# A change to a kernel

A Trainium2 kernel in raw Bass. Each change is traced through the code before it is run; then its result is given, and at the end why.

## The inputs

From the reference program:

~~~python
kernel_name = 'mk_decoder_postln_d1_seqx_r8_b4d205'
~~~

The reference program's inputs, by name, type and shape:

~~~text
x: float32 [32, 64, 128]
ctx_1024: float32 [32, 64, 128]
L0_attn_Wqkv: float32 [384, 128]
L0_attn_Wout: float32 [128, 128]
L0_xattn_Wq: float32 [128, 128]
L0_xattn_bq: float32 [128]
L0_xattn_Wk: float32 [128, 128]
L0_xattn_bk: float32 [128]
L0_xattn_Wv: float32 [128, 128]
L0_xattn_bv: float32 [128]
L0_xattn_Wo: float32 [128, 128]
L0_xattn_bo: float32 [128]
L0_ffn_Wr: float32 [128, 8]
L0_ffn_W1: float32 [8, 128, 512]
L0_ffn_b1: float32 [8, 512]
L0_ffn_W2: float32 [8, 512, 128]
L0_ffn_b2: float32 [8, 128]
~~~

## The kernel

This version passes the check below. Parts that the changes do not touch are left out, as marked.

~~~python
from contextlib import ExitStack
import concourse.bass as bass
from concourse import mybir
import numpy as np
F32 = mybir.dt.float32
ALU = mybir.AluOpType
ACT = mybir.ActivationFunctionType
AX = mybir.AxisListType
P = 128
BATCH, SEQ, D = 32, 64, 128
PAIRS = BATCH // 2
HEADS, DH = 16, 8
SCALE = 1.0 / float(np.sqrt(DH))
SOFTMAX_EPS = 1e-6
CLIP_FLOOR = float(np.exp(-50.0))
LN_EPS = 1e-5
E = 8
FF = 512
FJ = FF // P
TOPK = 2
CAP = int(SEQ / E * 1.25)
PSLOT = 2 * CAP
ESLOT = PAIRS * PSLOT
DSLOT = E * PSLOT
BSLOT = E * CAP
A, B = 0, 1
def need(eng, sem, count):
    if isinstance(count, int) and count <= 0:
        return
    eng.wait_ge(sem, count)
def capped(n):
    return min(n, PAIRS) if isinstance(n, int) else n
def peeled(eng, count, body, first=1):
    for m in range(first):
        body(m)
    with eng.Fori(first, count) as m:
        body(m)
# ... lines 38 to 45 stand in the diff
        run(i)
    for i in range(PAIRS, PAIRS + 3):
        run(i)
def decoder_kernel(nc, t_in, out):
    with ExitStack() as ctx:
        def sb(name, shape):
            return ctx.enter_context(nc.sbuf_tensor(name, shape, F32))
        def sem(name):
            return ctx.enter_context(nc.semaphore(name))
        def sem2(name):
            return [sem(name + "_self"), sem(name + "_cross")]
        xT = sb("xT", [P, PAIRS * P])
        cT = sb("cT", [P, PAIRS * P])
        xnat = sb("xnat", [P, PAIRS, D])
        x1b_all = sb("x1b_all", [P, PAIRS, D])
        x2_all = sb("x2_all", [P, PAIRS, D])
        logits = sb("logits", [P, PAIRS, E])
        ident = sb("ident", [P, P])
        hmask = sb("hmask", [P, 4, SEQ])
        before = sb("before", [P, P])
        rank = sb("rank", [P, E])
        slotno = sb("slotno", [P, PSLOT])
# ... lines 68 to 75 stand in the diff
        bv_cols = sb("bv_cols", [P, P])
        bo_all = sb("bo_all", [P, D])
        wr = sb("wr", [P, E])
        b1 = sb("b1", [P, E, FJ])
        b2 = sb("b2", [P, E])
        mhalf = sb("mhalf", [P, 1])
        xs = [sb(f"xs{n}", [P, 2, 2, SEQ]) for n in (A, B)]
# ... lines 83 to 96 stand in the diff
        VE = [sb(f"VE{n}", [P, 1]) for n in (A, B)]
        RS = [sb(f"RS{n}", [P, 1]) for n in (A, B)]
        XN = [sb(f"XN{n}", [P, D]) for n in (A, B)]
        x2T = sb("x2T", [P, P])
        rmax = sb("rmax", [P, PAIRS])
# ... lines 102 to 110 left out
        x2s = [sb(f"x2s{n}", [P, D]) for n in range(2)]
# ... lines 112 to 114 left out
        w2 = [sb(f"w2_{n}", [P, FJ, D]) for n in range(2)]
        HT = [sb(f"HT{n}", [P, FJ, ESLOT]) for n in range(2)]
        yg_in = [sb(f"yg_in{n}", [P, 4, BSLOT]) for n in range(2)]
        yg = [sb(f"yg{n}", [P, 4, P]) for n in range(2)]
        res = [sb(f"res{n}", [P, D]) for n in range(2)]
        bank = [ctx.enter_context(nc.psum_tensor(f"bank{n}", [P, 512], F32)) for n in range(8)]
        S_bank = [bank[0], bank[1]]
        PT_bank = [bank[2], bank[3]]
        QV_bank = bank[4]
        K_bank = bank[5]
        O_bank = bank[6]
# ... lines 126 to 140 stand in the diff
        ye_done = [sem("ye_done0"), sem("ye_done1")]
        h_done, h_ready_act, h_ready_dve = sem("h_done"), sem("h_ready_act"), sem("h_ready_dve")
        y_ready = [sem("yexp_ready0"), sem("yexp_ready1")]
        x2s_ready = [sem("x2s_ready0"), sem("x2s_ready1")]
        d_done = [sem("d_done0"), sem("d_done1")]
        buf_ready = [sem("buf_ready0"), sem("buf_ready1")]
        ygin_ready = [sem("ygin_ready0"), sem("ygin_ready1")]
        ygt_done = [sem("ygt_done0"), sem("ygt_done1")]
        yg_ready = [sem("yg_ready0"), sem("yg_ready1")]
        c_done = [sem("c_done0"), sem("c_done1")]
        fr_ready, fst, fmv = [sem("fr0"), sem("fr1")], [sem("fst0"), sem("fst1")], [sem("fmv0"), sem("fmv1")]
        fve, frs, res_ready = [sem("fve0"), sem("fve1")], [sem("frs0"), sem("frs1")], [sem("res0"), sem("res1")]
        router, rz_ready, rexp_ready = sem("router"), sem("rz_ready"), sem("rexp_ready")
        chosen_ready, pos_done, disp_ready, gdisp_ready = sem("chosen_ready"), sem("pos_done"), sem("disp_ready"), sem("gdisp_ready")
# ... lines 155 to 161 stand in the diff
            def load(dst, name, s, view=None):
                src = t_in[name] if view is None else view
                sp.dma_start(dst, src).then_inc(s, 16)
                return 1
            half = PAIRS * P // 8
            n = load(xT[:, 0:half], "xT", first_in, t_in["xT"][:, 0:half])
            n += load(wq[A][:], "wq_self", first_in) + load(wk[A][:], "wk_self", first_in)
# ... lines 169 to 179 stand in the diff
            def weights(e, k):
                sp.dma_start(w1[k][:], t_in["w1"][bass.ds(e, 1)].rearrange("o c f -> c (o f)")).then_inc(w_in[k], 16)
                sp.dma_start(w2[k][:], t_in["w2"][bass.ds(e, 1)].rearrange("o (j p) c -> p (o j) c", p=P)).then_inc(w_in[k], 16)
            weights(0, 0)
# ... lines 184 to 188 left out
            with sp.Fori(0, PAIRS // 2) as m:
                for k in range(2):
                    sp.wait_ge(res_ready[k], m + 1)
                    sp.dma_start(out[bass.ds(2 * m + k, 1)].rearrange("o t c -> t (o c)"), res[k][:]).then_inc(out_done, 16)
            sp.wait_ge(out_done, 16 * PAIRS)
        @block.gpsimd
        def _(pool):
            for n in (A, B):
                nc.gpsimd.memset(QZ[n][:], 0.0)
                nc.gpsimd.memset(VB[n][:], 0.0)
# ... lines 199 to 210 stand in the diff
                need(pool, k_done[n], u)
                src = xt_view[n][:, bass.ds(u, 1)].rearrange("p o b k -> p (o b) k")
                nc.gpsimd.tensor_copy(xs[n][:], src.unsqueeze(2).broadcast_to([P, 2, 2, SEQ])).then_inc(xs_ready[n], 1)
# ... lines 214 to 235 stand in the diff
                nc.gpsimd.tensor_copy(x2s[k][:], x2_all[:, bass.ds(p, 1)].rearrange("p o c -> p (o c)"))\
                    .then_inc(x2s_ready[k], 1)
            for k in range(2):
                copy_x2(k, k)
# ... lines 240 to 248 left out
            def copy_yg(p, k):
                d = yg_in[k][:].rearrange("p n (e s) -> p n e s", s=CAP)
                for b in range(2):
                    nc.gpsimd.tensor_copy(d[:, b], yv[:, bass.ds(p, 1), b].rearrange("p o e s -> p (o e) s"))
                    last = nc.gpsimd.tensor_copy(d[:, 2 + b], gv[:, bass.ds(p, 1), b].rearrange("p o e s -> p (o e) s"))
                last.then_inc(ygin_ready[k], 1)
# ... lines 255 to 267 left out
        def _(act):
            def spread_queries(n, u):
                need(act, qv_done[n], u + 1)
                need(act, s_done[n], 2 * u)
                for g in range(4):
                    r = slice(32 * g, 32 * g + 32)
                    src = QV_bank[r, 0:P].rearrange("p (b q) -> p b q", b=2)
                    if n == A:
                        last = nc.scalar.activation(QZ[n][r, :, g], src, ACT.Copy)
                    else:
                        last = nc.scalar.activation(QZ[n][r, :, g], src, ACT.Identity, bias=bias[r, 0:1])
# ... lines 279 to 303 stand in the diff
                    need(act, qv_done[B], u)
                    nc.scalar.activation(x1T[:].rearrange("p b q -> p (b q)"), Y_bank[:, P:2 * P], ACT.Copy)\
                        .then_inc(xt_ready[n], 1)
                else:
                    need(act, lg_done, u)
                    nc.scalar.activation(x2T[:], Y_bank[:, P:2 * P], ACT.Copy).then_inc(xt_ready[n], 1)
            def keep_logits(u):
                need(act, lg_done, u + 1)
                nc.scalar.activation(logits[:, bass.ds(u, 1)].rearrange("p o e -> p (o e)"), Y_bank[:, 2 * P:2 * P + E],
# ... lines 313 to 343 stand in the diff
            bufv = buf[:].rearrange("p e (u s) -> p u e s", s=PSLOT)
            with act.Fori(0, PAIRS // 2) as m:
                act.wait_ge(d_done[0], m + 1)
                nc.scalar.activation(bufv[:, bass.ds(2 * m, 1)].rearrange("p o e s -> p (o e) s"),
                                     bank[0][:, 0:DSLOT].rearrange("p (e s) -> p e s", s=PSLOT), ACT.Copy).then_inc(buf_ready[0], 1)
            def hidden(e, k, j, m):
                act.wait_ge(h_done, FJ * e + j + 1)
                if not isinstance(m, int) or m > 0:
                    act.wait_ge(ye_done[k], m)
                nc.scalar.activation(HT[k][:, j], bank[j][:, 0:ESLOT], ACT.Relu,
                                     bias=b1[:, bass.ds(e, 1), j]).then_inc(h_ready_act, 1)
            def experts(m):
                for k in range(2):
# ... lines 357 to 362 left out
                    nc.scalar.activation(yexp[:, bass.ds(2 * m, 1)].rearrange("p o s -> p (o s)"), bank[4][:, 0:ESLOT],
                                         ACT.Identity, bias=b2[:, bass.ds(2 * m, 1)]).then_inc(y_ready[0], 1)
# ... lines 365 to 367 left out
            def keep_turned(m):
                for k in range(2):
                    act.wait_ge(ygt_done[k], m + 1)
                    need(act, c_done[k], m)
                    nc.scalar.activation(yg[k][0:BSLOT].rearrange("p n c -> p (n c)"), bank[k][0:BSLOT, :], ACT.Copy)\
                        .then_inc(yg_ready[k], 1)
            peeled(act, PAIRS // 2, keep_turned)
        @block.tensor
        def _(pe):
# ... lines 377 to 405 stand in the diff
                need(pe, km_ready[n], u + 1)
                need(pe, z_ready[n], 2 * u + b)
                for gp in range(2):
                    last = mm(S_bank[n][:, 256 * gp:256 * gp + 256], QZ[n][:, b, 2 * gp:2 * gp + 2], KM[n][:, b],
# ... lines 410 to 416 stand in the diff
                last.then_inc(t_done[n], 1)
# ... lines 418 to 525 stand in the diff
            pe.wait_ge(bo_ready, 1)
            pipeline(pe, iteration)
            pe.wait_ge(chosen_ready, 1)
            mm(bank[6][:, 0:PAIRS * E], before[:], chosen[:].rearrange("p u e -> p (u e)"), start=True, stop=True)\
                .then_inc(pos_done, 1)
            pe.wait_ge(disp_ready, 1)
            def dispatch(m):
                for k in range(2):
                    need(pe, x2s_ready[k], m + 1)
                    need(pe, buf_ready[k], m)
                    mm(bank[k][:, 0:DSLOT], x2s[k][:], disp[:, bass.ds(2 * m + k, 1)].rearrange("p o e s -> p (o e s)"),
# ... lines 537 to 547 left out
            def down(e, k, m):
# ... lines 549 to 552 left out
                for j in range(FJ):
                    last = mm(bank[4 + k][:, 0:ESLOT], w2[k][:, j], HT[k][:, j], start=(j == 0), stop=(j == FJ - 1))
                last.then_inc(ye_done[k], 1)
# ... lines 556 to 567 left out
            def turn_pair(k, m):
# ... lines 569 to 571 left out
                for n in range(4):
                    last = nc.tensor.transpose(bank[k][0:BSLOT, P * n:P * n + P], yg_in[k][:, n], ident[:])
                last.then_inc(ygt_done[k], 1)
            def combine(k, m):
                pe.wait_ge(yg_ready[k], m + 1)
                need(pe, fr_ready[k], m)
                for b in range(2):
                    last = mm(bank[6 + k][:, 0:D], yg[k][0:BSLOT, 2 + b], yg[k][0:BSLOT, b], start=(b == 0), stop=(b == 1))
                last.then_inc(c_done[k], 1)
# ... lines 581 to 592 left out
        def _(dve):
            V = nc.vector
            def mask_keys(n, u):
                need(dve, k_done[n], u + 1)
                need(dve, s_done[n], 2 * u)
                src = K_bank[:, 0:P].rearrange("p (b k) -> p b k", b=2)
                if n == A:
                    V.tensor_tensor(KM[n][:], src.unsqueeze(2).broadcast_to([P, 2, 4, SEQ]), headed(hmask[:], 2), ALU.mult)\
                        .then_inc(km_ready[n], 1)
                else:
                    for b in range(2):
                        last = V.scalar_tensor_tensor(KM[n][:, b], headed(src[:, b], 4), bias[:, 1:2], hmask[:],
                                                      ALU.add, ALU.mult)
                    last.then_inc(km_ready[n], 1)
            def row_max(n, u, b):
                need(dve, s_done[n], 2 * u + b + 1)
                V.tensor_reduce(MX[n][:, b], S_bank[n][:].rearrange("p (h k) -> p h k", k=SEQ), AX.X, ALU.max)\
                    .then_inc(mx_ready[n], 1)
            def less_max(n, u, b):
                need(dve, mx_ready[n], 2 * u + b + 1)
# ... lines 613 to 639 stand in the diff
                    x = xnat[:, bass.ds(u, 1)]
                else:
                    need(dve, x1b_ready, u + 1)
                    x = x1b_all[:, bass.ds(u, 1)]
                V.tensor_tensor(R[n][:], Y_bank[:, 0:D], x.rearrange("p o c -> p (o c)"), ALU.add).then_inc(r_ready[n], 1)
                need(dve, r_ready[n], u + 1)
                V.bn_stats(ST[n][:], R[n][:]).then_inc(st_ready[n], 1)
                dve.wait_ge(rest_in, 16 * REST)
                need(dve, st_ready[n], u + 1)
                V.bn_aggr(MV[n][:], ST[n][:]).then_inc(mv_ready[n], 1)
                need(dve, mv_ready[n], u + 1)
                V.tensor_scalar(VE[n][:], MV[n][:, 1:2], LN_EPS, None, ALU.add).then_inc(ve_ready[n], 1)
            def layer_norm(n, u):
                need(dve, rs_ready[n], u + 1)
                need(dve, xt_done[n], u)
                need(dve, x1b_ready if n == A else x2_kept, u)
                V.tensor_scalar(XN[n][:], R[n][:], MV[n][:, 0:1], RS[n][:], ALU.subtract, ALU.mult)\
                    .then_inc(xn_ready[n], 1)
# ... lines 658 to 696 stand in the diff
                count[0] += 1
                ins.then_inc(router, 1)
                dve.wait_ge(router, count[0])
            wide = lambda t: t[:].unsqueeze(2).broadcast_to([P, PAIRS, E])
            dve.wait_ge(lg_ready, PAIRS)
            then(V.tensor_reduce(rmax[:], logits[:], AX.X, ALU.max))
            V.tensor_tensor(rz[:], logits[:], wide(rmax), ALU.subtract).then_inc(rz_ready, 1)
            dve.wait_ge(rexp_ready, 1)
            then(V.tensor_reduce(rmax[:], prob[:], AX.X, ALU.add))
            then(V.reciprocal(rmax[:], rmax[:]))
            then(V.tensor_tensor(prob[:], prob[:], wide(rmax), ALU.mult))
            left = prob
            for k in range(TOPK):
                then(V.tensor_reduce(rmax[:], left[:], AX.X, ALU.max))
                then(V.tensor_tensor(cand[:], left[:], wide(rmax), ALU.is_equal))
                then(V.tensor_tensor(cand[:], cand[:], headed(rank[:], PAIRS), ALU.mult))
# ... lines 713 to 718 left out
            V.tensor_tensor(chosen[:], pick[0][:], pick[1][:], ALU.add).then_inc(chosen_ready, 1)
# ... lines 720 to 724 left out
            V.tensor_tensor(disp[:].rearrange("p u e s -> p (u e) s"), headed(slotno[:], PAIRS * E),
                            flat(place).unsqueeze(2).broadcast_to([P, PAIRS * E, PSLOT]), ALU.is_equal).then_inc(disp_ready, 1)
# ... lines 727 to 732 left out
            V.tensor_tensor(gdisp[:].rearrange("p u e s -> p (u e) s"), disp[:].rearrange("p u e s -> p (u e) s"),
                            flat(gate).unsqueeze(2).broadcast_to([P, PAIRS * E, PSLOT]), ALU.mult).then_inc(gdisp_ready, 1)
# ... lines 735 to 745 left out
            def odd_result(m):
                dve.wait_ge(ye_done[1], m + 1)
                V.tensor_scalar(yexp[:, bass.ds(2 * m + 1, 1)].rearrange("p o s -> p (o s)"), bank[5][:, 0:ESLOT],
                                b2[:, bass.ds(2 * m + 1, 1)], None, ALU.add).then_inc(y_ready[1], 1)
# ... lines 750 to 753 left out
            def sum_stats(k, m):
                dve.wait_ge(c_done[k], m + 1)
                need(dve, res_ready[k], m)
                V.tensor_tensor(R[k][:], bank[6 + k][:, 0:D], x2_all[:, bass.ds(2 * m + k, 1)].rearrange("p o c -> p (o c)"),
                                ALU.add).then_inc(fr_ready[k], 1)
                dve.wait_ge(fr_ready[k], m + 1)
                V.bn_stats(ST[k][:], R[k][:]).then_inc(fst[k], 1)
                dve.wait_ge(rest_in, 16 * REST)
                dve.wait_ge(fst[k], m + 1)
                V.bn_aggr(MV[k][:], ST[k][:]).then_inc(fmv[k], 1)
                dve.wait_ge(fmv[k], m + 1)
                V.tensor_scalar(VE[k][:], MV[k][:, 1:2], LN_EPS, None, ALU.add).then_inc(fve[k], 1)
            def finish(m):
                for k in range(2):
                    sum_stats(k, m)
                for k in range(2):
                    dve.wait_ge(frs[k], m + 1)
                    need(dve, out_done, 32 * m)
                    V.tensor_scalar(res[k][:], R[k][:], MV[k][:, 0:1], RS[k][:], ALU.subtract, ALU.mult)\
                        .then_inc(res_ready[k], 1)
            peeled(dve, PAIRS // 2, finish)
FIRST = 6
REST = 17
def kernel(x, ctx_1024, L0_attn_Wqkv, L0_attn_Wout, L0_xattn_Wq, L0_xattn_bq, L0_xattn_Wk, L0_xattn_bk, L0_xattn_Wv,
           L0_xattn_bv, L0_xattn_Wo, L0_xattn_bo, L0_ffn_Wr, L0_ffn_W1, L0_ffn_b1, L0_ffn_W2, L0_ffn_b2):
# ... lines 779 to 787 stand in the diff
    tok, batch = row % SEQ, row // SEQ
    hh = (row // DH) % 4
    f = np.float32
    slot = np.where(batch[:, None, None] == np.arange(2)[None, :, None], np.arange(CAP)[None, None, :], -2)
    arrays = {
        "xT": c(x.reshape(PAIRS * P, D).T),
# ... lines 794 to 803 stand in the diff
        "w1": c(np.asarray(L0_ffn_W1)), "w2": c(np.asarray(L0_ffn_W2)),
        "b1": c(np.asarray(L0_ffn_b1).reshape(E, FJ, P).transpose(2, 0, 1)),
# ... lines 806 to 811 stand in the diff
    }
    nc = bacc.Bacc("TRN2", target_bir_lowering=False, num_devices=1)
    t_in = {k: nc.dram_tensor(f"in_{k}", v.shape, F32, kind="ExternalInput").ap() for k, v in arrays.items()}
    out = nc.dram_tensor("out", (PAIRS, P, D), F32, kind="ExternalOutput").ap()
    decoder_kernel(nc, t_in, out)
    r = run_bass_kernel_spmd(nc, [{f"in_{k}": v for k, v in arrays.items()}], core_ids=[0])
    return r.results[0]["out"].reshape(BATCH, SEQ, D)
~~~

## The check

Each version is built for the chip and then run in the instruction-level simulator with its race detector on. The run must end, and the outputs must be finite and agree with the reference within bounds. A version can fail by a data race, a semaphore race, a deadlock, NaN or inf, wrong values, a read of memory that it has not written, or a refusal by the build. The simulator fills memory that was never written with NaN and refuses most reads of bytes that still belong to an earlier tile.

## Change 1, to the kernel above

~~~diff
--- before.py
+++ after.py
@@ -38,8 +38,7 @@
 def pipeline(eng, iteration):
     def run(i):
         live = lambda u: not isinstance(u, int) or 0 <= u < PAIRS
-        units = (i, i - 2, i - 1, i - 3)
-        iteration(*[u if live(u) else None for u in units])
+        iteration(*[u if live(u) else None for u in (i, i - 1, i - 2, i - 3)])
     for i in range(4):
         run(i)
     with eng.Fori(4, PAIRS) as i:
@@ -68,8 +67,8 @@
         wq = [sb("wq_self", [P, D]), sb("wq_cross", [P, D])]
         wk = [sb("wk_self", [P, D]), sb("wk_cross", [P, D])]
         wv = [sb("wv_self", [P, D]), sb("wv_cross", [P, D])]
-        wo = [sb("wo_self", [P, 2, D]), sb("wo_cross", [P, 2, D])]
-        wo_full = sb("wo_full", [P, D])
+        wo = [sb("wo_self", [P, D]), sb("wo_cross", [P, D])]
+        ones_sel = sb("ones_sel", [P, 2, 32])
         bias = sb("bias", [P, 4])
         bo_row = sb("bo_row", [1, D])
         ones_row = sb("ones_row", [1, P])
@@ -83,14 +82,13 @@
         x1T = sb("x1T", [P, 2, SEQ])
         QZ = [sb(f"QZ{n}", [P, 2, 4, SEQ]) for n in (A, B)]
         KM = [sb(f"KM{n}", [P, 2, 4, SEQ]) for n in (A, B)]
-        VB = [sb(f"VB{n}", [P, 2, 2, 2, 2, 18]) for n in (A, B)]
+        VB = [sb(f"VB{n}", [P, 8, 96]) for n in (A, B)]
         MX = [sb(f"MX{n}", [P, 2, 8]) for n in (A, B)]
         PZ = [sb(f"PZ{n}", [P, 2, 8, SEQ]) for n in (A, B)]
         PT = [sb(f"PT{n}", [P, 2, 4, P]) for n in (A, B)]
-        DEN = [sb(f"DEN{n}", [P, 8, 2]) for n in (A, B)]
-        REC = [sb(f"REC{n}", [P, 8, 2]) for n in (A, B)]
-        ON = [sb(f"ON{n}", [P, 8, 2, 8]) for n in (A, B)]
-        OT = [sb(f"OT{n}", [P, 2, SEQ]) for n in (A, B)]
+        DEN = sb("DEN", [P, P])
+        REC = [sb(f"REC{n}", [P, P]) for n in (A, B)]
+        ON = [sb(f"ON{n}", [P, P]) for n in (A, B)]
         R = [sb(f"R{n}", [P, D]) for n in (A, B)]
         ST = [sb(f"ST{n}", [P, 6]) for n in (A, B)]
         MV = [sb(f"MV{n}", [P, 2]) for n in (A, B)]
@@ -126,15 +124,15 @@
         Y_bank = bank[7]
         first_in, rest_in, out_done = sem("first_in"), sem("rest_in"), sem("out_done")
         w_in = [sem("w_in0"), sem("w_in1")]
-        zero_ready, ones_ready, bv_ready = sem("zero_ready"), sem("ones_ready"), sem("bv_ready")
+        zero_ready, bv_ready = sem("zero_ready"), sem("bv_ready")
         bo_sum, bo_ready = sem("bo_sum"), sem("bo_ready")
         xs_ready = sem2("xs_ready")
         qv_done, k_done = sem2("qv_done"), sem2("k_done")
         qz_ready, vb_ready, km_ready = sem2("qz_ready"), sem2("vb_ready"), sem2("km_ready")
         s_done, mx_ready, z_ready, p_ready = sem2("s_done"), sem2("mx_ready"), sem2("z_ready"), sem2("p_ready")
+        clip_go, clip_ready = [sem("clip_go0"), sem("clip_go1")], sem("clip_ready")
         t_done, pt_ready, pv_done = sem2("t_done"), sem2("pt_ready"), sem2("pv_done")
-        den_ready, rec_ready, on_ready = sem2("den_ready"), sem2("rec_ready"), sem2("on_ready")
-        ot_done, ot_ready, y_done = sem2("ot_done"), sem2("ot_ready"), sem2("y_done")
+        den_ready, rec_ready, on_ready, y_done = sem("den_ready"), sem2("rec_ready"), sem2("on_ready"), sem2("y_done")
         r_ready, st_ready, mv_ready, ve_ready = sem2("r_ready"), sem2("st_ready"), sem2("mv_ready"), sem2("ve_ready")
         rs_ready, xn_ready, xt_done, xt_ready = sem2("rs_ready"), sem2("xn_ready"), sem2("xt_done"), sem2("xt_ready")
         x1b_ready, x2_kept, lg_done, lg_ready = sem("x1b_ready"), sem("x2_kept"), sem("lg_done"), sem("lg_ready")
@@ -155,7 +153,6 @@
         def headed(ap, n):
             return ap.unsqueeze(1).broadcast_to([ap.shape[0], n, *ap.shape[1:]])
         xt_view = [t[:, :].rearrange("p (u b k) -> p u b k", b=2, k=SEQ) for t in (xT, cT)]
-        O_view = O_bank[:, 0:288].rearrange("p (n g h d) -> p n g h d", n=8, g=2, h=2)
         block = ctx.enter_context(nc.Block())
         @block.sync
         def _(sp):
@@ -169,11 +166,11 @@
             n += load(wv[A][:], "wv_self", first_in) + load(hmask[:], "hmask", first_in)
             n += load(ident[:], "ident", first_in)
             assert n == FIRST
-            n = load(wo[A][:], "wo_self", rest_in) + load(xnat[:], "xnat", rest_in)
+            n = load(wo[A][:], "wo_self", rest_in) + load(ones_sel[:], "ones_sel", rest_in) + load(xnat[:], "xnat", rest_in)
             n += load(xT[:, half:], "xT", rest_in, t_in["xT"][:, half:])
             n += load(cT[:], "cT", rest_in)
             for dst, name in ((wq[B], "wq_cross"), (wk[B], "wk_cross"), (wv[B], "wv_cross"), (wo[B], "wo_cross"),
-                              (wo_full, "wo_full"), (bias, "bias"), (bo_row, "bo_row"), (wr, "wr"), (b1, "b1"),
+                              (bias, "bias"), (bo_row, "bo_row"), (wr, "wr"), (b1, "b1"),
                               (b2, "b2"), (before, "before"), (rank, "rank"), (slotno, "slotno")):
                 n += load(dst[:], name, rest_in)
             assert n == REST
@@ -199,12 +196,6 @@
             nc.gpsimd.memset(mhalf[:], -0.5)
             nc.gpsimd.memset(ones_row[:], 1.0).then_inc(zero_ready, 1)
             pool.wait_ge(zero_ready, 1)
-            for hl in range(2):
-                for n in (A, B):
-                    ones = VB[n][:].rearrange("p b g l h (e j) -> p (b g l h) e j", e=2)
-                    last = nc.gpsimd.memset(ones[64 * hl:64 * hl + 64, :, hl, DH:DH + 1], 1.0)
-                last.then_inc(ones_ready, 1)
-                pool.wait_ge(ones_ready, hl + 1)
             pool.wait_ge(rest_in, 16 * REST)
             nc.gpsimd.tensor_copy(bv_cols[:], bias[:, 2:3].broadcast_to([P, P])).then_inc(bv_ready, 1)
             def stage(n, u):
@@ -214,22 +205,36 @@
             def power(n, u):
                 need(pool, ve_ready[n], u + 1)
                 nc.gpsimd.tensor_tensor(RS[n][:], VE[n][:], mhalf[:], ALU.pow).then_inc(rs_ready[n], 1)
-            def iteration(ha, hb, ta, tb):
-                if ha is not None:
-                    stage(A, ha)
-                if hb is not None:
-                    stage(B, hb)
-                if ta is not None:
-                    power(A, ta)
-                    need(pool, bo_ready, 1) if isinstance(ta, int) else None
-                    need(pool, xn_ready[A], ta + 1)
-                    nc.gpsimd.tensor_tensor(x1b_all[:, bass.ds(ta, 1)].rearrange("p o c -> p (o c)"), XN[A][:],
-                                            bo_all[:], ALU.add).then_inc(x1b_ready, 1)
-                if tb is not None:
-                    power(B, tb)
-                    need(pool, xn_ready[B], tb + 1)
-                    nc.gpsimd.tensor_copy(x2_all[:, bass.ds(tb, 1)].rearrange("p o c -> p (o c)"), XN[B][:])\
-                        .then_inc(x2_kept, 1)
+            def clip(u, b):
+                pool.wait_ge(zero_ready, 1)
+                need(pool, clip_go[b], u + 1)
+                half = PZ[A][:, b].rearrange("p h k -> p (h k)")
+                nc.gpsimd.tensor_scalar(half, half, CLIP_FLOOR, None, ALU.max).then_inc(clip_ready, 1)
+            def keep_x1(u):
+                need(pool, xn_ready[A], u + 1)
+                if isinstance(u, int):
+                    pool.wait_ge(bo_ready, 1)
+                nc.gpsimd.tensor_tensor(x1b_all[:, bass.ds(u, 1)].rearrange("p o c -> p (o c)"), XN[A][:],
+                                        bo_all[:], ALU.add).then_inc(x1b_ready, 1)
+            def keep_x2(u):
+                need(pool, xn_ready[B], u + 1)
+                nc.gpsimd.tensor_copy(x2_all[:, bass.ds(u, 1)].rearrange("p o c -> p (o c)"), XN[B][:])\
+                    .then_inc(x2_kept, 1)
+            def iteration(u0, u1, u2, u3):
+                if u2 is not None:
+                    stage(B, u2)
+                    power(A, u2)
+                if u0 is not None:
+                    stage(A, u0)
+                if u1 is not None:
+                    clip(u1, 0)
+                if u2 is not None:
+                    keep_x1(u2)
+                if u1 is not None:
+                    clip(u1, 1)
+                if u3 is not None:
+                    power(B, u3)
+                    keep_x2(u3)
             pipeline(pool, iteration)
             pool.wait_ge(x2_kept, PAIRS)
             def copy_x2(p, k):
@@ -279,25 +284,21 @@
                 last.then_inc(qz_ready[n], 1)
             def spread_values(n, u):
                 need(act, pv_done[n], 2 * u)
-                src = QV_bank[:, P:3 * P].rearrange("p (m h d) -> p m h d", h=2, d=DH)
-                dst = VB[n][:].rearrange("p b g l h (e j) -> p (b g l h) e j", e=2)
+                src = QV_bank[:, P:3 * P].rearrange("p (m g h d) -> p m g h d", g=2, h=2, d=DH)
+                dst = VB[n][:].rearrange("p m (h j) -> p m h j", h=2)
                 for hl in range(2):
                     r = slice(64 * hl, 64 * hl + 64)
-                    last = nc.scalar.activation(dst[r, :, hl, 0:DH], src[r, :, hl], ACT.Copy)
+                    last = nc.scalar.activation(dst[r, :, :, DH * hl:DH * hl + DH], src[r, :, :, hl], ACT.Copy)
                 last.then_inc(vb_ready[n], 1)
             def exponentials(n, u, b):
                 need(act, z_ready[n], 2 * u + b + 1)
-                nc.scalar.activation(PZ[n][:, b], PZ[n][:, b], ACT.Exp, scale=SCALE).then_inc(p_ready[n], 1)
+                nc.scalar.activation(PZ[n][:, b], PZ[n][:, b], ACT.Exp, scale=SCALE)\
+                    .then_inc(clip_go[b] if n == A else p_ready[n], 1)
             def turned_probs(n, u, b):
                 need(act, t_done[n], 2 * u + b + 1)
                 need(act, pv_done[n], 2 * u + b - 1)
                 nc.scalar.activation(PT[n][:, b].rearrange("p m q -> p (m q)"), PT_bank[n][:], ACT.Copy)\
                     .then_inc(pt_ready[n], 1)
-            def turned_heads(n, u):
-                need(act, ot_done[n], u + 1)
-                need(act, y_done[n], u)
-                nc.scalar.activation(OT[n][:].rearrange("p g q -> p (g q)"), K_bank[:, P:2 * P], ACT.Copy)\
-                    .then_inc(ot_ready[n], 1)
             def turned_x(n, u):
                 need(act, xt_done[n], u + 1)
                 if n == A:
@@ -313,31 +314,33 @@
                                      ACT.Copy).then_inc(lg_ready, 1)
             act.wait_ge(first_in, 16 * FIRST)
             act.wait_ge(zero_ready, 1)
-            act.wait_ge(ones_ready, 2)
-            def iteration(ha, hb, ta, tb):
-                if ha is not None:
-                    spread_queries(A, ha)
-                    spread_values(A, ha)
-                if hb is not None:
-                    if isinstance(hb, int) and hb == 0:
+            def iteration(u0, u1, u2, u3):
+                if u1 is not None:
+                    exponentials(A, u1, 0)
+                    exponentials(A, u1, 1)
+                if u2 is not None:
+                    turned_x(A, u2)
+                    if isinstance(u2, int) and u2 == 0:
                         act.wait_ge(rest_in, 16 * REST)
-                    spread_queries(B, hb)
-                    spread_values(B, hb)
-                if ta is not None:
-                    turned_heads(A, ta)
-                if tb is not None:
-                    turned_heads(B, tb)
-                for b in range(2):
-                    if ha is not None:
-                        exponentials(A, ha, b)
-                    if hb is not None:
-                        exponentials(B, hb, b)
-                        turned_probs(B, hb, b)
-                if ta is not None:
-                    turned_x(A, ta)
-                if tb is not None:
-                    turned_x(B, tb)
-                    keep_logits(tb)
+                    spread_queries(B, u2)
+                    spread_values(B, u2)
+                if u1 is not None:
+                    turned_probs(A, u1, 0)
+                if u2 is not None:
+                    exponentials(B, u2, 0)
+                if u1 is not None:
+                    turned_probs(A, u1, 1)
+                if u2 is not None:
+                    exponentials(B, u2, 1)
+                if u0 is not None:
+                    spread_queries(A, u0)
+                    spread_values(A, u0)
+                if u2 is not None:
+                    turned_probs(B, u2, 0)
+                    turned_probs(B, u2, 1)
+                if u3 is not None:
+                    turned_x(B, u3)
+                    keep_logits(u3)
             pipeline(act, iteration)
             act.wait_ge(rz_ready, 1)
             nc.scalar.activation(prob[:], rz[:], ACT.Exp).then_inc(rexp_ready, 1)
@@ -377,29 +380,17 @@
             mm = nc.tensor.matmul
             def project(n, u):
                 need(pe, xs_ready[n], u + 1)
-                if n == A:
-                    need(pe, vb_ready[A], u)
-                    need(pe, vb_ready[B], u - 2)
-                    q_src = xs[A][:, :, 0]
-                else:
-                    need(pe, vb_ready[A], capped(u + 3))
-                    need(pe, vb_ready[B], u)
+                def bank_read(ready):
+                    need(pe, ready[A], u if n == A else capped(u + 2))
+                    need(pe, ready[B], u - 1 if n == A else u)
+                if n == B:
                     need(pe, xt_ready[A], u + 1)
-                    q_src = x1T[:]
-                mm(QV_bank[:, 0:P], wq[n][:], q_src, start=True, stop=True)
+                bank_read(vb_ready)
+                mm(QV_bank[:, 0:P], wq[n][:], xs[A][:, :, 0] if n == A else x1T[:], start=True, stop=True)
                 for b in range(2):
                     last = mm(QV_bank[:, P * (b + 1):P * (b + 2)], xs[n][:, b], wv[n][:], start=True, stop=True)
                 last.then_inc(qv_done[n], 1)
-                if n == A:
-                    need(pe, km_ready[A], u)
-                    need(pe, km_ready[B], u - 2)
-                    need(pe, ot_ready[A], u - 1)
-                    need(pe, ot_ready[B], u - 3)
-                else:
-                    need(pe, km_ready[A], capped(u + 3))
-                    need(pe, km_ready[B], u)
-                    need(pe, ot_ready[A], u + 1)
-                    need(pe, ot_ready[B], u - 1)
+                bank_read(km_ready)
                 mm(K_bank[:, 0:P], wk[n][:], xs[n][:, :, 0], start=True, stop=True).then_inc(k_done[n], 1)
             def scores(n, u, b):
                 need(pe, qz_ready[n], u + 1)
@@ -410,7 +401,7 @@
                               start=True, stop=True)
                 last.then_inc(s_done[n], 1)
             def turn_probs(n, u, b):
-                need(pe, p_ready[n], 2 * u + b + 1)
+                need(pe, clip_ready if n == A else p_ready[B], 2 * u + b + 1)
                 need(pe, pt_ready[n], 2 * u + b)
                 for m in range(4):
                     last = nc.tensor.transpose(PT_bank[n][:, P * m:P * m + P], PZ[n][:, b, 2 * m:2 * m + 2].rearrange("p h k -> p (h k)"), ident[:])
@@ -418,108 +409,73 @@
             def weigh_values(n, u, b):
                 need(pe, pt_ready[n], 2 * u + b + 1)
                 need(pe, vb_ready[n], u + 1)
-                if n == A:
-                    need(pe, on_ready[A], u)
-                    need(pe, on_ready[B], u - 2)
-                else:
-                    need(pe, on_ready[A], capped(u + 3))
-                    need(pe, on_ready[B], u)
-                for gp in range(2):
+                need(pe, on_ready[A], u if n == A else capped(u + 2))
+                need(pe, on_ready[B], u - 1 if n == A else u)
+                for col, sums in ((0, False), (P, True)):
                     for hp in range(2):
-                        c = 36 * (4 * b + 2 * gp + hp)
-                        last = mm(O_bank[:, c:c + 36], PT[n][:, b, 2 * gp + hp], VB[n][:, b, gp, :, hp],
-                                  start=True, stop=True)
+                        for g in range(4):
+                            w = ones_sel[:, hp] if sums else VB[n][:, 4 * b + g, 32 * hp:32 * hp + 32]
+                            q = SEQ * (g % 2)
+                            last = mm(O_bank[32 * g:32 * g + 32, col + SEQ * b:col + SEQ * b + SEQ], w,
+                                      PT[n][:, b, 2 * (g // 2) + hp, q:q + SEQ], start=(hp == 0), stop=(hp == 1))
                 last.then_inc(pv_done[n], 1)
-            def turn_heads(n, u):
+            def project_out(n, u):
                 need(pe, on_ready[n], u + 1)
                 if n == A:
-                    need(pe, km_ready[A], capped(u + 2))
-                    need(pe, km_ready[B], u)
-                    need(pe, ot_ready[A], u)
-                    need(pe, ot_ready[B], u - 2)
-                else:
-                    need(pe, km_ready[A], capped(u + 4))
-                    need(pe, km_ready[B], capped(u + 2))
-                    need(pe, ot_ready[A], capped(u + 3))
-                    need(pe, ot_ready[B], u)
-                nc.tensor.transpose(K_bank[:, P:2 * P], ON[n][:].rearrange("p m h d -> p (m h d)"), ident[:])\
-                    .then_inc(ot_done[n], 1)
-            def project_out(n, u):
-                pe.wait_ge(rest_in, 16 * REST)
-                need(pe, ot_ready[n], u + 1)
-                if n == A:
-                    need(pe, lg_ready, u - 2)
+                    need(pe, lg_ready, u - 1)
                     need(pe, xt_ready[A], u)
                 else:
-                    need(pe, r_ready[A], capped(u + 3))
                     need(pe, xt_ready[A], capped(u + 2))
                     need(pe, lg_ready, u)
-                for b in range(2):
-                    r = slice(64 * b, 64 * b + 64)
-                    for g in range(2):
-                        last = mm(Y_bank[r, 0:D], OT[n][r, g], wo[n][r, g], start=(g == 0), stop=(g == 1))
-                last.then_inc(y_done[n], 1)
+                mm(Y_bank[:, 0:D], ON[n][:], wo[n][:], start=True, stop=True).then_inc(y_done[n], 1)
             def turn_x(n, u):
                 need(pe, xn_ready[n], u + 1)
-                if n == A:
-                    need(pe, r_ready[B], u - 1)
-                    need(pe, lg_ready, u - 2)
-                else:
-                    need(pe, xt_ready[A], capped(u + 3))
                 nc.tensor.transpose(Y_bank[:, P:2 * P], XN[n][:], ident[:]).then_inc(xt_done[n], 1)
             def route(u):
                 need(pe, xt_ready[B], u + 1)
                 mm(Y_bank[:, 2 * P:2 * P + E], x2T[:], wr[:], start=True, stop=True).then_inc(lg_done, 1)
             pe.wait_ge(first_in, 16 * FIRST)
-            def iteration(ha, hb, ta, tb):
-                if ha is not None:
-                    project(A, ha)
-                if hb is not None:
-                    project(B, hb)
-                if ha is not None:
-                    scores(A, ha, 0)
-                if ta is not None:
-                    if isinstance(ta, int) and ta == 0:
-                        pe.wait_ge(rest_in, 16 * REST)
-                    turn_heads(A, ta)
-                if hb is not None:
-                    scores(B, hb, 0)
-                if tb is not None:
-                    turn_heads(B, tb)
-                if ha is not None:
-                    scores(A, ha, 1)
-                if ta is not None:
-                    project_out(A, ta)
-                if ha is not None:
-                    turn_probs(A, ha, 0)
-                if hb is not None:
-                    scores(B, hb, 1)
-                if tb is not None:
-                    project_out(B, tb)
-                if hb is not None:
-                    turn_probs(B, hb, 0)
-                if ha is not None:
-                    weigh_values(A, ha, 0)
-                    turn_probs(A, ha, 1)
-                if ta is not None:
-                    turn_x(A, ta)
-                if hb is not None:
-                    turn_probs(B, hb, 1)
-                if ha is not None:
-                    weigh_values(A, ha, 1)
-                if tb is not None:
-                    turn_x(B, tb)
-                if hb is not None:
-                    weigh_values(B, hb, 0)
-                if tb is not None:
-                    route(tb)
-                if hb is not None:
-                    weigh_values(B, hb, 1)
+            def iteration(u0, u1, u2, u3):
+                if u1 is not None:
+                    scores(A, u1, 0)
+                if u2 is not None:
+                    project_out(A, u2)
+                if u3 is not None:
+                    weigh_values(B, u3, 0)
+                if u1 is not None:
+                    scores(A, u1, 1)
+                if u3 is not None:
+                    weigh_values(B, u3, 1)
+                if u2 is not None:
+                    turn_x(A, u2)
+                    project(B, u2)
+                if u1 is not None:
+                    turn_probs(A, u1, 0)
+                if u2 is not None:
+                    scores(B, u2, 0)
+                if u1 is not None:
+                    turn_probs(A, u1, 1)
+                    weigh_values(A, u1, 0)
+                if u3 is not None:
+                    project_out(B, u3)
+                if u2 is not None:
+                    scores(B, u2, 1)
+                if u1 is not None:
+                    weigh_values(A, u1, 1)
+                if u0 is not None:
+                    project(A, u0)
+                if u3 is not None:
+                    turn_x(B, u3)
+                if u2 is not None:
+                    turn_probs(B, u2, 0)
+                    turn_probs(B, u2, 1)
+                if u3 is not None:
+                    route(u3)
             def bias_out():
                 pe.wait_ge(rest_in, 16 * REST)
                 pe.wait_ge(bv_ready, 1)
                 pe.wait_ge(zero_ready, 1)
-                mm(Y_bank[:, 3 * P:4 * P], bv_cols[:], wo_full[:], start=True, stop=False)
+                mm(Y_bank[:, 3 * P:4 * P], bv_cols[:], wo[B][:], start=True, stop=False)
                 mm(Y_bank[:, 3 * P:4 * P], ones_row[:], bo_row[:], start=False, stop=True).then_inc(bo_sum, 1)
             pe.wait_ge(zero_ready, 1)
             bias_out()
@@ -613,27 +569,17 @@
                 need(dve, t_done[n], 2 * u + b - 1)
                 V.tensor_tensor(PZ[n][:, b], S_bank[n][:].rearrange("p (h k) -> p h k", k=SEQ),
                                 MX[n][:, b].unsqueeze(2).broadcast_to([P, 8, SEQ]), ALU.subtract).then_inc(z_ready[n], 1)
-            def turned_probs(n, u, b):
-                need(dve, t_done[n], 2 * u + b + 1)
-                need(dve, pv_done[n], 2 * u + b - 1)
-                V.tensor_scalar(PT[n][:, b].rearrange("p m q -> p (m q)"), PT_bank[n][:], CLIP_FLOOR, None, ALU.max)\
-                    .then_inc(pt_ready[n], 1)
             def normalise(n, u):
                 need(dve, pv_done[n], 2 * u + 2)
-                need(dve, ot_done[n], u)
-                for g in range(2):
-                    r = slice(64 * g, 64 * g + 64)
-                    den = O_view[r, :, g, :, DH]
-                    last = V.tensor_scalar(DEN[n][r], den, SOFTMAX_EPS if n == A else 0.0, None, ALU.add)
-                last.then_inc(den_ready[n], 1)
-                need(dve, den_ready[n], u + 1)
-                V.reciprocal(REC[n][:], DEN[n][:]).then_inc(rec_ready[n], 1)
+                den = O_bank[:, P:2 * P]
+                if n == A:
+                    V.tensor_scalar(DEN[:], den, SOFTMAX_EPS, None, ALU.add).then_inc(den_ready, 1)
+                    need(dve, den_ready, u + 1)
+                    den = DEN[:]
+                V.reciprocal(REC[n][:], den).then_inc(rec_ready[n], 1)
                 need(dve, rec_ready[n], u + 1)
-                for g in range(2):
-                    r = slice(64 * g, 64 * g + 64)
-                    last = V.tensor_tensor(ON[n][r], O_view[r, :, g, :, 0:DH],
-                                           REC[n][r].unsqueeze(3).broadcast_to([64, 8, 2, DH]), ALU.mult)
-                last.then_inc(on_ready[n], 1)
+                need(dve, y_done[n], u)
+                V.tensor_tensor(ON[n][:], O_bank[:, 0:P], REC[n][:], ALU.mult).then_inc(on_ready[n], 1)
             def residual(n, u):
                 need(dve, y_done[n], u + 1)
                 if n == A:
@@ -658,39 +604,34 @@
             dve.wait_ge(first_in, 16 * FIRST)
             dve.wait_ge(bo_sum, 1)
             V.tensor_copy(bo_all[:], Y_bank[:, 3 * P:4 * P]).then_inc(bo_ready, 1)
-            def iteration(ha, hb, ta, tb):
-                if ha is not None:
-                    mask_keys(A, ha)
-                if hb is not None:
-                    mask_keys(B, hb)
-                if ha is not None:
-                    row_max(A, ha, 0)
-                    less_max(A, ha, 0)
-                if hb is not None:
-                    row_max(B, hb, 0)
-                    less_max(B, hb, 0)
-                if ha is not None:
-                    row_max(A, ha, 1)
-                    less_max(A, ha, 1)
-                if ta is not None:
-                    residual(A, ta)
-                if ha is not None:
-                    turned_probs(A, ha, 0)
-                if hb is not None:
-                    row_max(B, hb, 1)
-                    less_max(B, hb, 1)
-                if ta is not None:
-                    layer_norm(A, ta)
-                if tb is not None:
-                    residual(B, tb)
-                if ha is not None:
-                    turned_probs(A, ha, 1)
-                if tb is not None:
-                    layer_norm(B, tb)
-                if ha is not None:
-                    normalise(A, ha)
-                if hb is not None:
-                    normalise(B, hb)
+            def iteration(u0, u1, u2, u3):
+                if u1 is not None:
+                    row_max(A, u1, 0)
+                    less_max(A, u1, 0)
+                if u2 is not None:
+                    residual(A, u2)
+                if u1 is not None:
+                    row_max(A, u1, 1)
+                    less_max(A, u1, 1)
+                if u2 is not None:
+                    layer_norm(A, u2)
+                if u3 is not None:
+                    normalise(B, u3)
+                if u2 is not None:
+                    mask_keys(B, u2)
+                    row_max(B, u2, 0)
+                    less_max(B, u2, 0)
+                if u3 is not None:
+                    residual(B, u3)
+                if u2 is not None:
+                    row_max(B, u2, 1)
+                    less_max(B, u2, 1)
+                if u3 is not None:
+                    layer_norm(B, u3)
+                if u1 is not None:
+                    normalise(A, u1)
+                if u0 is not None:
+                    mask_keys(A, u0)
             pipeline(dve, iteration)
             count = [0]
             def then(ins):
@@ -779,9 +720,6 @@
     import concourse.bacc as bacc
     from concourse.bass_utils import run_bass_kernel_spmd
     c = np.ascontiguousarray
-    def by_group(w):
-        t = np.asarray(w).T.reshape(2, 2, 32, D).transpose(0, 2, 1, 3).reshape(64, 2, D)
-        return c(np.concatenate([t, t], axis=0))
     x, ctx_1024 = np.asarray(x), np.asarray(ctx_1024)
     wqkv = np.asarray(L0_attn_Wqkv).T
     row = np.arange(P)
@@ -794,10 +732,9 @@
         "cT": c(ctx_1024.reshape(PAIRS * P, D).T),
         "xnat": c(x.reshape(PAIRS, P, D).transpose(1, 0, 2)),
         "wq_self": c(wqkv[:, 0:D]), "wk_self": c(wqkv[:, D:2 * D]), "wv_self": c(wqkv[:, 2 * D:3 * D]),
-        "wo_self": by_group(L0_attn_Wout),
+        "wo_self": c(np.asarray(L0_attn_Wout).T),
         "wq_cross": c(np.asarray(L0_xattn_Wq).T), "wk_cross": c(np.asarray(L0_xattn_Wk).T),
-        "wv_cross": c(np.asarray(L0_xattn_Wv).T), "wo_cross": by_group(L0_xattn_Wo),
-        "wo_full": c(np.asarray(L0_xattn_Wo).T),
+        "wv_cross": c(np.asarray(L0_xattn_Wv).T), "wo_cross": c(np.asarray(L0_xattn_Wo).T),
         "bias": c(np.stack([np.asarray(b) for b in (L0_xattn_bq, L0_xattn_bk, L0_xattn_bv, L0_xattn_bo)], axis=1)),
         "bo_row": c(np.asarray(L0_xattn_bo)[None, :]),
         "wr": c(np.asarray(L0_ffn_Wr)),
@@ -806,6 +743,8 @@
         "b2": c(np.asarray(L0_ffn_b2).T),
         "ident": np.eye(P, dtype=f),
         "hmask": c(np.broadcast_to((hh[:, None, None] == np.arange(4)[None, :, None]), (P, 4, SEQ)).astype(f)),
+        "ones_sel": c(np.broadcast_to((np.arange(4)[None, None, :, None] == 2 * np.arange(2)[None, :, None, None]
+                                       + batch[:, None, None, None]), (P, 2, 4, DH)).reshape(P, 2, 32).astype(f)),
         "before": ((tok[:, None] < tok[None, :]) & (batch[:, None] == batch[None, :])).astype(f),
         "rank": c(np.broadcast_to(E - np.arange(E), (P, E)).astype(f)),
         "slotno": c(slot.reshape(P, PSLOT).astype(f)),
~~~

### Trace

1. The hunks, in order:
- `pipeline`: units become `(i, i-1, i-2, i-3)`, called u0..u3.
- SBUF: `wo` is [P,D]; `wo_full` and `OT` go; `ones_sel` [P,2,32] comes; `VB` is [P,8,96]; `DEN` is single; `REC` and `ON` are [P,P].
- Semaphores: `ones_ready`, `ot_*` and paired `den_ready` go; `clip_go[0/1]` and `clip_ready` come.
- sync: loads. Pool: ones memsets go, `clip` comes, new order.
- ACT: `spread_values`, `exponentials`, `turned_probs(A)`, new order.
- PE: `bank_read`, `weigh_values` into O_bank 0:2P by column tile, `project_out` straight from `ON`, new order.
- DVE: no clip, new `normalise`, new order. Host: plain `wo`, `ones_sel`.

2. Load count. rest_in: wo_self, ones_sel, xnat = 3; xT tail and cT = 5; the list has 4 + 5 + 3 = 12 names; 17 = REST. FIRST is untouched. The removed `rest_in` wait in `project_out` is covered by `bias_out`, which waits `16 * REST` on PE before the pipeline. `wo[B]` now holds Wo.T, exactly what `wo_full` held.

3. Value layout. Is each head's V placed where its probabilities land? S partition is (gl,q), column 256gp+64h4+k. Transpose m=2gp+hp gives PT partition (h4 parity, k), column (gl,q). `weigh_values` takes PT block `2*(g//2)+hp`, column `SEQ*(g%2)`: group g, heads 2hp and 2hp+1. `spread_values` writes VB at 48·(pair)+8·hl+d for rows of half hl. Window 0:32 holds pair 0 at 0..15; window 32:64 holds pair 1 at 48..63, offsets 16..31. Output partition is 32g+8·h4+d, column 64b+q. The remaining window bytes come from `memset(VB[n][:], 0.0)`, and ACT waits `zero_ready`. ON is thus the transposed head output, and `mm(Y_bank[:, 0:D], ON, wo)` gives rows (b,q), matching `xnat`.

4. Denominator. `ones_sel[p,hp,h4,:]` is 1 where h4 == 2hp + p//64, the same placement as V. Broadcast (P,2,4,1) to (P,2,4,8) to (P,2,32) is valid. A adds the epsilon; B previously added 0.0, so reading PSUM directly changes nothing. After subtracting the row maximum, a B sum is at least about 1.

5. Accumulation bits in O_bank. Do starts wipe an open group? For one col, hp=0 visits g=0..3, each a distinct quadrant, then hp=1 adds in the same quadrants. The Trainium skill's PSUM page says `first_mm` clears bits over bank × written quadrants; no other start in quadrant g comes between a pair. Data of b=0 survives, since only bits are cleared. Output starts of 0/32/64/96 with M=32 are legal by the TensorE page.

6. Clip. ACT exp increments `clip_go[b]`; Pool waits u+1, clips in place, increments `clip_ready`; PE waits 2u+b+1. Next overwrite of PZ[A][:,b] is `less_max`, waiting `t_done >= 2u+b-1`, exactly unit u-1's transpose of that half, which followed its clip. B never was clipped.

7. QV and K banks. Middle trip i=6: `project(B,4)` waits A counts 6 (A units 0..5, projected through trip 5) and B counts 4. `project(A,6)` waits A 6 and B 5, which covers unit 4. First trips: i=2, `project(B,0)` waits A 2. Last: i=17, `capped(17)` = 16. The `vb_ready` increment follows the queries' reads on ACT, a strict FIFO.

8. O_bank. Trip 6: `weigh_values(B,3)` waits on_ready[A] 5 (unit 4, normalised in trip 5) and on_ready[B] 3. `weigh_values(A,5)` waits A 5 and B 4, that is `normalise(B,3)` of this trip. Both O regions are read before `on_ready`, so no PE write overlaps a DVE read. i=18: capped(17)=16.

9. Y_bank, with several waits removed. `project_out(A,4)` waits lg_ready 3, the logits of unit 2, last Y read of trip 5; residual(B,2) precedes through PE's earlier xn_ready wait. `turn_x(A,4)` waits xn_ready[A] 5, after residual(A,4). `project_out(B,3)` waits xt_ready[A] 5, the ACT copy of unit 4. `turn_x(B,3)` waits xn_ready[B] 4, `route` waits xt_ready[B] 4. `bo_sum` copy is closed by `pe.wait_ge(bo_ready, 1)`. Every reader is ordered, ACT against DVE included.

10. Rewrites on DVE. R[A] for unit u: y_done[A] u+1 lies behind PE's xt_ready[A] u, hence after layer_norm(A,u-1). ON waits y_done u. REC and DEN: pv_done comes after PE's on_ready wait. The single DEN serves A only, and each use waits `den_ready`, `rec_ready`.

11. Deadlock, middle trip. Does any engine's early item need a later one?
- PE `scores(A,u1,0)`, `project_out(A,u2)`, `weigh(B,u3,0)` need only last trip. `scores(A,u1,1)` needs less_max(A,0), first on DVE.
- DVE residual(A,u2), Pool power(A,u2) behind `stage(B,u2)` (k_done of last trip), then layer_norm, `turn_x(A)`, ACT `turned_x` and `project(B,u2)`.
- `turn_probs(A,u1,0)` needs clip 0; Pool's `stage(A,u0)` needs last trip's k_done. `scores(B,u2,0)` needs mask_keys(B), after normalise(B,u3), whose PE work is done.
- `turn_probs(A,u1,1)` needs clip 1 behind `keep_x1(u2)`, needing layer_norm(A,u2): already free. It also needs ACT `turned_probs(A,0)`, after spread(B), whose project is earlier.
- `project_out(B,u3)` frees residual(B), then row_max(B,1). `weigh(A,u1,1)` needs ACT past exp(B,0): free. `project(A,u0)` needs vb/km of B u2: done. ACT spread(A,u0) needs it and `pv_done` 2u0, both earlier on PE.
- `turn_x(B,u3)` needs power(B), after clip 1; `turn_probs(B)` follows spread(A). No cycle.

12. Prologue and tail. i=0: project(A,0), all negative or zero needs vanish. i=3: project_out(B,0) waits xt_ready[A] 2, supplied by u2=1. i=16..18 drop u0, u1, u2 with caps at 16. x1T overwrite waits qv_done[B] u.

13. Space and operands. Growth is 3840+256+384+896 bytes less 1024+512+1024, about 2.8 KB. Visible large buffers stay far below 208 KiB. Pool touches only SBUF; ACT copies have three free dims; DVE takes one PSUM tensor each. Left-out lines are not judged.

14. No suspicion survives. The riskiest new access is `weigh_values(A,u1,0)` writing O_bank across from `normalise(B,u3)`; `need(pe, on_ready[B], u - 1 ...)` closes it. Residual risk lies in a builder rule on the column tile at partition 96 or a missed wait. The forecast is a pass.

Verdict before the run: it passes the check (chance of passing: 85 in 100).

### Result

The version passed the check.

## Why change 1 passed

A near version deadlocked:

~~~text
DeadlockException: Deadlock detected!
simulate(): machine quiescent with 11 timeline(s) still parked — deadlock:
  Core 0: ACT waits for PE, PE waits for ACT.
  The program has branches, so an instruction said to be still to come may never run.
  Core 0: ACT is stuck at I-488 (EventSemaphore, just before kernel.py:300): t_done_cross (Sem133) is 3 and must be >= 4. PE I-1096 (Matmult, kernel.py:407) would add 1, but comes 5 instructions after I-1090, where PE is stuck; 6 more instructions would add to it.
[cut]
~~~

From that version to this one:

~~~diff
--- before.py
+++ after.py
@@ -469,8 +469,7 @@
                 if u2 is not None:
                     turn_probs(B, u2, 0)
+                    turn_probs(B, u2, 1)
                 if u3 is not None:
                     route(u3)
-                if u2 is not None:
-                    turn_probs(B, u2, 1)
             def bias_out():
                 pe.wait_ge(rest_in, 16 * REST)
~~~

The new order could most easily break at the end of each trip, where `route(u3)` needs `xt_ready[B]` at u3+1. ACT raises it only in `turned_x(B, u3)`, issued after `turned_probs(B, u2, 0)` and `turned_probs(B, u2, 1)`. The second of these waits for `t_done[B]` at 2·u2+2, so PE must issue `turn_probs(B, u2, 1)` before `route(u3)`. This version does: that call stands directly before `if u3 is not None:` and `route(u3)`.

The near version put `route(u3)` between the two transposes. The first trip with a u3 is i=3, with u2=1 and u3=0. By then B's unit 0 gave two increments and `turn_probs(B, 1, 0)` the third. The message agrees: `t_done_cross` is 3 and must be >= 4, and the PE Matmult I-1096 that would add 1 comes 5 instructions after I-1090, where PE is stuck. I-1090 is likely route's wait on `xt_ready[B]`; the message does not name the semaphore.

The deciding rule comes from the code: each engine's queue reaches its waits in the order written, so two engines that each wait on an increment issued later by the other never move. The remaining cross-engine edges follow the trip order, and the bank waits cover every PSUM reader.

The trace in hindsight. The forecast was right. Step 11 decided it by walking the cross-engine waits, but it stops at `turn_probs(B)` following spread(A) and never sets `route(u3)` against ACT's order, which is the edge the near version broke. Step 9 names route's wait on `xt_ready[B]` only as bank protection. "No cycle" was therefore true but not fully argued. Recounted: 17 `rest_in` loads, growth of 5376 less 2560 = 2816 bytes, O_bank waits of 5 and 3 and then 5 and 4 in trip 6, and Y_bank waits of 3 and 5. The pass settles step 14's doubts, a builder rule on the column tile at partition 96 and a missed wait, for this build and simulator; a chip was not run.

To carry over. When a software pipeline is reordered by hand on several engines, set the last calls of each trip side by side: if one engine waits for B's second transpose before it copies x, the engine that makes both must issue that transpose before the call that needs the copy. Check it in the first trip in which all the stages involved are live.
